# A change to a kernel

A Trainium2 kernel in Tile for eight cores. Each change is traced through the code before it is run; then its result is given, and at the end why.

## The inputs

From the reference program:

~~~python
kernel_name = 'mk_xattn_ffn_d1_seqx_r4_8832a4'
~~~

The reference program's inputs, by name, type and shape, before any split over the cores:

~~~text
x: bfloat16 [16, 128, 256]
ctx_1024: bfloat16 [16, 128, 256]
L0_xattn_w_q: bfloat16 [256, 256]
L0_xattn_b_q: bfloat16 [256]
L0_xattn_w_k: bfloat16 [256, 256]
L0_xattn_b_k: bfloat16 [256]
L0_xattn_w_v: bfloat16 [256, 256]
L0_xattn_b_v: bfloat16 [256]
L0_xattn_w_o: bfloat16 [256, 256]
L0_xattn_b_o: bfloat16 [256]
L0_ffn_W_fc: bfloat16 [1024, 256]
L0_ffn_W_proj: bfloat16 [256, 1024]
~~~

## The kernel

This version passes the check below.

~~~python
from contextlib import ExitStack
import concourse.tile as tile
from concourse import bass, mybir
from concourse.libnrt import (
    PhysicalAddress,
    get_dma_mask_from_physical,
    logical_to_physical_core_id,
)
CORES = 8
EPS = 1e-5
ALL = ("core_a", "core_b", "hbm")
def input_shard_spec():
    return {
        "x": (ALL, None, None), "ctx_1024": (ALL, None, None),
        "L0_ffn_W_fc": (ALL, None), "L0_ffn_W_proj": (None, ALL),
    }
def lif_thresholds(beta=0.9, steps=5):
    def count(y):
        mem, n = 0.0, 0
        for _ in range(steps):
            mem = beta * mem + y - (1.0 if mem > 1.0 else 0.0)
            n += mem > 1.0
        return n
    out = []
    for k in range(1, steps + 1):
        lo, hi = 0.0, 4.0
        for _ in range(80):
            mid = 0.5 * (lo + hi)
            lo, hi = (lo, mid) if count(mid) >= k else (mid, hi)
        out.append(lo)
    return out
def kernel(tc: tile.TileContext, ins: dict, outs: list) -> None:
    nc = tc.nc
    bf, f32, i32 = mybir.dt.bfloat16, mybir.dt.float32, mybir.dt.int32
    Alu, Act = mybir.AluOpType, mybir.ActivationFunctionType
    P, D, H, F, NB = 128, 256, 16, 1024, 2
    S5 = 5.0
    out = outs[0]
    with (
        tc.sbuf_pool(name="const", bufs=1) as cp,
        tc.sbuf_pool(name="work", bufs=2) as wp,
        tc.psum_pool(name="psum", bufs=1) as ps,
    ):
        ring, taken = list(range(8)), [0]
        def bank(shape, dt=f32, at=None):
            if at is None:
                at = ring.pop(0)
                ring.append(at)
            taken[0] += 1
            return ps.tile(shape, dt, name=f"s{taken[0]}", offset=2048 * at)
        def vcopy(dst, src):
            nc.vector.tensor_copy(dst, src)
        def acopy(dst, src):
            nc.scalar.copy(dst, src)
        def mm(dst, lhsT, rhs, start=True, stop=True, **kw):
            nc.tensor.matmul(dst, lhsT=lhsT, rhs=rhs, start=start, stop=stop, **kw)
        with tc.manual_schedule(), ExitStack() as ctx_stack:
            def load(name, ap, shape):
                t = cp.tile(shape, bf, name=name)
                nc.sync.dma_start(out=t[:], in_=ap)
                return t
            def wload(n):
                return load(n, ins["L0_xattn_" + n][:, :].rearrange("(c p) d -> p c d", p=P), [P, 2, D])
            x = load("x_sb", ins["x"][:, :, :].rearrange("b s d -> s b d"), [P, NB, D])
            ctx = load("ctx_sb", ins["ctx_1024"][:, :, :].rearrange("b s d -> s b d"), [P, NB, D])
            wk, wq = wload("w_k"), wload("w_q")
            wfc = load("wfc", ins["L0_ffn_W_fc"][:, :], [P, 1, D])
            wpr = load("wpr", ins["L0_ffn_W_proj"][:, :].rearrange("(c p) f -> p c f", p=P), [P, 2, P])
            wv, wo = wload("w_v"), wload("w_o")
            WS = (176, 80)
            CS = (slice(0, WS[0]), slice(WS[0], D))
            bqk = cp.tile([P, D], bf, name="bqk")
            bvo = cp.tile([P, D], bf, name="bvo")
            def bload(eng, t, i, n):
                eng.dma_start(out=t[i:i + 1, :], in_=ins["L0_xattn_" + n][:].unsqueeze(0))
            junk = cp.tile([P, D], bf, name="junk")
            nc.vector.memset(junk[:], 0.5)
            for t in (bqk, bvo):
                nc.vector.memset(t[:].bitcast(mybir.dt.uint32), 0)
            nc.vector.memset(bvo[32:33, CS[1]], 0.5)
            ident = cp.tile([P, P], bf, name="ident")
            nc.gpsimd.memset(ident[:], 1.0)
            nc.gpsimd.affine_select(
                out=ident[:], in_=ident[:], pattern=[[1, P]], compare_op=Alu.is_equal,
                fill=0.0, base=0, channel_multiplier=-1,
            )
            pidx = cp.tile([P, 1], i32, name="pidx")
            nc.gpsimd.iota(pidx[:], pattern=[[0, 1]], base=0, channel_multiplier=1)
            bload(nc.sync, bvo, 0, "b_v")
            bload(nc.sync, bvo, 1, "b_o")
            bload(nc.gpsimd, bqk, 0, "b_k")
            bload(nc.gpsimd, bqk, 1, "b_q")
            def warm(n, cols=D):
                wt = bank([P, D])
                for _ in range(n):
                    mm(wt[:, :cols], junk[:, :P], junk[:, :cols])
            warm(11)
            mhalf = cp.tile([P, 1], f32, name="mhalf")
            nc.vector.memset(mhalf[:], -0.5)
            V = cp.tile([P, NB, H, 17], bf, name="V")
            nc.vector.memset(V[:, :, :, 16:17], 1.0)
            pbit = cp.tile([P, 1], i32, name="pbit")
            nc.vector.tensor_scalar(pbit[:], pidx[:], 16, None, Alu.bitwise_and)
            mask = cp.tile([P, 2], f32, name="mask")
            nc.vector.tensor_scalar(mask[:, 1:2], pbit[:], 0.25 / 16, None, Alu.mult)
            nc.vector.tensor_scalar(mask[:, 0:1], mask[:, 1:2], -1.0, 0.25, Alu.mult, Alu.add)
            cen = cp.tile([P, 2, D], bf, name="cen")
            nc.vector.memset(cen[:], -1.0 / D)
            wmine = cp.tile([P, 4, P], bf, name="wmine")
            wall = cp.tile([P, CORES, 4 * P], bf, name="wall")
            every = [cp.tile([P, CORES - 1, D], bf, name=f"every{b}") for b in range(NB)]
            cc = ctx_stack.enter_context(tc.collective(
                replica_groups=[list(range(CORES))], shared_outs=[t[:] for t in (wall, *every)], sems=1 + NB))
            stats = cp.tile([P, NB, 6], f32, name="stats")
            mv = cp.tile([P, NB, 2], f32, name="mv")
            rstd = cp.tile([P, NB], f32, name="rstd")
            xn = cp.tile([P, NB, D], bf, name="xn")
            xc = cp.tile([P, NB, D], bf, name="xc")
            for b in range(NB):
                nc.vector.bn_stats(stats[:, b, :], x[:, b, :])
                nc.vector.bn_aggr(mv[:, b, :], stats[:, b, :])
                nc.vector.tensor_scalar(rstd[:, b:b + 1], mv[:, b, 1:2], EPS, None, Alu.add)
                nc.gpsimd.tensor_tensor(rstd[:, b:b + 1], rstd[:, b:b + 1], mhalf[:], Alu.pow)
            def norm_apply(b):
                nc.vector.tensor_scalar(
                    xn[:, b, :], x[:, b, :], mv[:, b, 0:1], rstd[:, b:b + 1], Alu.subtract, Alu.mult
                )
            def center(b):
                nc.gpsimd.tensor_scalar(xc[:, b, :], x[:, b, :], mv[:, b, 0:1], S5, Alu.subtract, Alu.mult)
            def transposed(dst, src, rs, cs, copy, at=None):
                pt = bank([P, len(cs), len(rs), P], bf, at)
                for i, c in enumerate(cs):
                    for j, r in enumerate(rs):
                        nc.tensor.transpose(pt[:, i, j, :], src[:, r, c * P:(c + 1) * P], ident[:])
                to = dst[:, cs[0]:cs[-1] + 1, rs[0] * P:(rs[-1] + 1) * P]
                if copy is None:
                    return lambda eng: eng(to, pt[:].rearrange("p c r q -> p c (r q)"))
                copy(to, pt[:].rearrange("p c r q -> p c (r q)"))
            def sq(name):
                return cp.tile([P, 2, D], bf, name=name)
            ctxT, xnT, wkT, wqT, wvT, woT, woC = (
                sq(n) for n in ("ctxT", "xnT", "wkT", "wqT", "wvT", "woT", "woC"))
            K = cp.tile([P, 2, D], bf, name="K")
            Q = cp.tile([P, 2, 2, D], bf, name="Q")
            def bsl(b):
                return slice(b * P, (b + 1) * P)
            def proj(pt, wT, actT, bias, b, c):
                mm(pt, bqk[:, c * P:(c + 1) * P], pick(bias), True, False)
                for k in range(2):
                    mm(pt, wT[:, k, c * P:(c + 1) * P], actT[:, k, bsl(b)], False, k == 1)
            def kproj(b, copy):
                kt = bank([P, 2, P])
                for c in range(2):
                    proj(kt[:, c, :], wkT, ctxT, 0, b, c)
                copy(K[:, :, bsl(b)], kt[:])
            def qproj(b, c, eng):
                qt = bank([P, P])
                proj(qt[:], wqT, xnT, 1, b, c)
                if eng == "v":
                    nc.vector.tensor_tensor(
                        Q[:, c, :, bsl(b)], qt[:].unsqueeze(1).to_broadcast([P, 2, P]),
                        mask[:].unsqueeze(2).to_broadcast([P, 2, P]), Alu.mult)
                else:
                    for i in range(2):
                        nc.scalar.mul(Q[:, c, i, bsl(b)], qt[:], mask[:, i:i + 1])
            def qproj_both(b):
                qt = bank([P, 2, P])
                for c in range(2):
                    proj(qt[:, c, :], wqT, xnT, 1, b, c)
                nc.vector.tensor_tensor(
                    Q[:, :, :, bsl(b)], qt[:].unsqueeze(2).to_broadcast([P, 2, 2, P]),
                    mask[:].unsqueeze(1).unsqueeze(3).to_broadcast([P, 2, 2, P]), Alu.mult)
            E = {}
            def scores(b, j):
                sc = bank([P, 2, 2, P])
                for c in range(2):
                    mm(sc[:, c, :, :], K[32 * j:32 * j + 32, c, bsl(b)], Q[32 * j:32 * j + 32, c, :, bsl(b)],
                       tile_position=(32 * j, 0))
                e = cp.tile([P, 2, 2, P], bf, name=f"e{b}{j}")
                nc.scalar.activation(e[:], sc[:], Act.Exp)
                E[b, j] = e
            def values():
                vt = bank([P, NB, D])
                for b in range(NB):
                    mm(vt[:, b, :], pick(0), bvo[:], True, False)
                    for k in range(2):
                        mm(vt[:, b, :], ctxT[:, k, bsl(b)], wvT[:, k, :], False, k == 1)
                nc.vector.tensor_scalar(
                    V[:, :, :, 0:16], vt[:].rearrange("p b (h e) -> p b h e", e=16), S5, None, Alu.mult)
            def pick(i, n=P, of=ident):
                return of[:, i:i + 1].to_broadcast([P, n])
            theta = cp.tile([P, 5], f32, name="theta")
            theta_eps = cp.tile([P, 5], f32, name="theta_eps")
            for k, th in enumerate(lif_thresholds()):
                nc.gpsimd.memset(theta[:, k:k + 1], th)
                nc.gpsimd.memset(theta_eps[:, k:k + 1], th * EPS * S5 * S5)
            identh = cp.tile([P, P], bf, name="identh")
            nc.gpsimd.tensor_scalar(identh[:], ident[:], 0.5, None, Alu.mult)
            mean_w = cp.tile([P, 1], bf, name="mean_w")
            nc.gpsimd.memset(mean_w[:], 1.0 / D)
            transposed(ctxT, ctx, (0, 1), (0, 1), acopy)
            transposed(wkT, wk, (0, 1), (0, 1), acopy)
            norm_apply(0)
            transposed(wqT, wq, (0, 1), (0, 1), vcopy)
            transposed(xnT, xn, (0,), (0, 1), vcopy)
            norm_apply(1)
            for c in range(2):
                nc.gpsimd.tensor_scalar(cen[:, c, c * P:(c + 1) * P], ident[:], -1.0 / D, None, Alu.add)
            kproj(0, acopy)
            qproj(0, 0, "v")
            qproj(0, 1, "a")
            transposed(xnT, xn, (1,), (0, 1), vcopy)
            kproj(1, acopy)
            wmt = bank([P, 4, P], bf)
            for k in range(2):
                nc.tensor.transpose(wmt[:, k, :], wfc[:, 0, k * P:(k + 1) * P], ident[:])
                nc.tensor.transpose(wmt[:, 2 + k, :], wpr[:, k, :], ident[:])
            vcopy(wmine[:], wmt[:])
            transposed(wvT, wv, (0, 1), (0, 1), vcopy)
            inc = cc.remote_dma_broadcast_einops(
                wall[:], wmine[:].rearrange("p k f -> p (k f)"), remote_sem=cc.sems[0], repeat="R p f -> S p R f")
            cc.wait_inc(cc.sems[0], inc, acquire=[wall[:]])
            center(0)
            center(1)
            browc = cp.tile([P, D], bf, name="browc")
            bsum = cp.tile([P, 1], f32, name="bsum")
            nc.vector.reduce_sum(bsum[:], bvo[:], axis=mybir.AxisListType.X)
            nc.gpsimd.tensor_scalar(bsum[:], bsum[:], -1.0 / D, None, Alu.mult)
            nc.gpsimd.tensor_scalar(browc[:], bvo[:], bsum[:], None, Alu.add)
            for j in range(4):
                scores(0, j)
            qproj_both(1)
            ident5 = cp.tile([P, P], bf, name="ident5")
            nc.vector.tensor_scalar(ident5[:], ident[:], S5, None, Alu.mult)
            sel = cp.tile([P, 1], bf, name="sel")
            nc.vector.tensor_tensor(sel[:], ident5[:, 1:2], ident5[:, 32:33], Alu.add)
            bo_pick = sel[:].to_broadcast([P, P])
            values()
            wct = bank([P, 2, D])
            for k in range(2):
                for r in range(2):
                    mm(wct[:, k, :], wo[:, r, k * P:(k + 1) * P], cen[:, r, :], r == 0, r == 1)
            vcopy(woC[:], wct[:])
            scores(1, 0)
            scores(1, 1)
            warm(2)
            fin = cp.tile([P, NB, D], bf, name="fin")
            atts, attTs, xcps, x2cs, x2s = {}, {}, {}, {}, {}
            rs, h2s, yss, inds = {}, {}, {}, {}
            def attend(b, half):
                    if half == 0:
                        atts[b] = wp.tile([P, 2, 2, 4, 16], bf, name="att")
                    att = atts[b]
                    at = bank([P, 2, 4, 17])
                    for jj in range(2):
                        j = 2 * half + jj
                        for c in range(2):
                            for i in range(2):
                                mm(at[:, c, 2 * jj + i, :], E[b, j][:, c, i, :], V[:, b, 8 * c + 2 * j + i, :])
                    rec = wp.tile([P, 2, 4], f32, name="rec")
                    nc.vector.reciprocal(rec[:], at[:, :, :, 16])
                    nc.vector.tensor_tensor(
                        att[:, :, half], at[:, :, :, 0:16], rec[:].unsqueeze(3).to_broadcast([P, 2, 4, 16]), Alu.mult)
            def attend_T(b, copy):
                atp = bank([P, 2, P], bf)
                attf = atts[b][:].rearrange("p c n h e -> p (c n h e)")
                for k in range(2):
                    nc.tensor.transpose(atp[:, k, :], attf[:, k * P:(k + 1) * P], ident[:])
                attT = wp.tile([P, 2, P], bf, name="attT")
                copy(attT[:], atp[:])
                attTs[b] = attT
            def center2_start(b):
                xcps[b] = [bank([P, P]) for _ in range(2)]
                for c in range(2):
                    cs = slice(c * P, (c + 1) * P)
                    mm(xcps[b][c][:], browc[:, cs], pick(1, of=ident5), True, False)
                    mm(xcps[b][c][:], xc[:, b, cs], ident[:], False, False)
            def center2(b, copies):
                x2c = wp.tile([P, 2, P], bf, name="x2c")
                for c in range(2):
                    for k in range(2):
                        mm(xcps[b][c][:], woC[:, k, c * P:(c + 1) * P], attTs[b][:, k, :], False, k == 1)
                    copies[c](x2c[:, c, :], xcps[b][c][:])
                x2cs[b] = x2c
            def variance(b):
                sqr = wp.tile([P, 2, P], bf, name="sqr")
                nc.gpsimd.tensor_tensor(sqr[:], x2cs[b][:], x2cs[b][:], Alu.mult)
                vb = bank([P, 1])
                for c in range(2):
                    mm(vb[:], sqr[:, c, :], mean_w[:], c == 0, c == 1)
                thr = wp.tile([P, 5], f32, name="thr")
                nthr = wp.tile([P, 5], f32, name="nthr")
                nc.vector.scalar_tensor_tensor(thr[:], theta[:], vb[:], theta_eps[:], Alu.mult, Alu.add)
                nc.vector.tensor_scalar(nthr[:], thr[:], -1.0, None, Alu.mult)
                return thr, nthr
            def residual(b):
                x2s[b] = bank([P, D], at=(5, 2)[b])
                mm(x2s[b][:], bo_pick, bvo[:], True, False)
                mm(x2s[b][:], ident5[:], x[:, b, :], False, False)
                for k in range(2):
                    mm(x2s[b][:], attTs[b][:, k, :], woT[:, k, :], False, False)
            hidden_units = ((0, 3), (3, 6), (6, 8))
            def hidden(b, n, eng):
                lo, hi = hidden_units[n]
                if n == 0:
                    rs[b] = wp.tile([P, 8, P], bf, name="r")
                    h2s[b] = wp.tile([P, 8, P], bf, name="h2")
                hp = bank([P, hi - lo, P])
                for f in range(lo, hi):
                    for k in range(2):
                        mm(hp[:, f - lo, :], wall[:, f, k * P:(k + 1) * P], x2cs[b][:, k, :], k == 0, k == 1)
                if eng == "v":
                    nc.vector.tensor_scalar(rs[b][:, lo:hi, :], hp[:], 0.0, None, Alu.max)
                else:
                    nc.scalar.activation(rs[b][:, lo:hi, :], hp[:], Act.Relu)
            def square(b, n):
                lo, hi = hidden_units[n]
                nc.vector.tensor_tensor(h2s[b][:, lo:hi, :], rs[b][:, lo:hi, :], rs[b][:, lo:hi, :], Alu.mult)
            def drive(b, c):
                y = bank([P, WS[c]])
                for f in range(8):
                    mm(y[:], h2s[b][:, f, :], wall[:, f, 2 * P + CS[c].start:2 * P + CS[c].stop], f == 0, f == 7)
                yss[b, c] = y
            def spikes(b, c, thr, nthr):
                ind = inds[b, c] = wp.tile([P, 5, WS[c]], bf, name=f"ind{c}")
                if c == 0:
                    shape = [P, 5, WS[0]]
                    nc.vector.tensor_tensor(
                        ind[:], yss[b, 0][:].unsqueeze(1).to_broadcast(shape),
                        thr[:].unsqueeze(2).to_broadcast(shape), Alu.is_gt)
                else:
                    for k in range(5):
                        nc.scalar.activation(ind[:, k, :], yss[b, 1][:], Act.Sign, bias=nthr[:, k:k + 1])
            def finish(b, eng):
                for n, m in enumerate((ident, identh)):
                    for k in range(5):
                        mm(x2s[b][:, CS[n]], m[:], inds[b, n][:, k, :], False, n == 1 and k == 4)
                if eng == "v":
                    nc.vector.tensor_scalar(fin[:, b, :], x2s[b][:], 0.2, None, Alu.mult)
                else:
                    nc.scalar.activation(fin[:, b, :], x2s[b][:], Act.Copy, scale=0.2)
            attend(0, 0)
            attend(0, 1)
            scores(1, 2)
            scores(1, 3)
            for at in (2, 5):
                ring.remove(at)
            evacuate = transposed(woT, wo, (0, 1), (0, 1), None, at=2)
            warm(3)
            attend(1, 0)
            attend_T(0, vcopy)
            center2_start(0)
            warm(3)
            center2(0, (acopy, acopy))
            evacuate(acopy)
            attend(1, 1)
            hidden(0, 0, "a")
            hidden(0, 1, "v")
            attend_T(1, vcopy)
            hidden(0, 2, "a")
            square(0, 0)
            center2_start(1)
            residual(0)
            square(0, 1)
            square(0, 2)
            center2(1, (acopy, acopy))
            t0 = variance(0)
            drive(0, 0)
            spikes(0, 0, *t0)
            hidden(1, 0, "a")
            hidden(1, 1, "a")
            hidden(1, 2, "a")
            drive(0, 1)
            for n in range(3):
                square(1, n)
            t1 = variance(1)
            spikes(0, 1, *t0)
            drive(1, 0)
            drive(1, 1)
            spikes(1, 0, *t1)
            spikes(1, 1, *t1)
            finish(0, "v")
            residual(1)
            finish(1, "a")
            dst = out[:, :, :].rearrange("(r b) s d -> s b r d", b=NB)
            for arm in tc.SwitchCoreId([mybir.EngineType.Pool, mybir.EngineType.SP], n=128):
                rank = arm.logical % CORES
                node = arm.logical - rank
                to = PhysicalAddress.from_phys(logical_to_physical_core_id(node))
                if rank == 0:
                    cc.wait_entry_barrier(synchronizes=[e[:] for e in every])
                    total = 0
                    for r in range(1, CORES):
                        frm = logical_to_physical_core_id(node + r)
                        total += bin(get_dma_mask_from_physical(frm, to.phys)).count("1")
                for b in range(NB):
                    if rank:
                        cc.remote_dma(
                            every[b][:, rank - 1, :], fin[:, b, :], remote_sem=cc.sems[1 + b],
                            pid=to.pnc, routing_id=to.rid,
                            dma_engine_mask=get_dma_mask_from_physical(arm.pa.phys, to.phys),
                        )
                    else:
                        nc.sync.dma_start(out=dst[:, b, 0, :], in_=fin[:, b, :])
                        cc.wait_inc(cc.sems[1 + b], total, acquire=[every[b][:]])
                        nc.sync.dma_start(out=dst[:, b, 1:, :], in_=every[b][:])
~~~

## The check

Each version is built for the chip and then run in the instruction-level simulator with its race detector on. The run must end, and the outputs must be finite and agree with the reference within bounds. A version can fail by a data race, a semaphore race, a deadlock, NaN or inf, wrong values, a read of memory that it has not written, or a refusal by the build. The simulator fills memory that was never written with NaN and refuses most reads of bytes that still belong to an earlier tile. Tile gives a tile its slot at its first write; tiles of one tag take their slots in the order in which the code first writes them, while other ready work may be reordered; a deadlock over slots is found when the kernel is built. The race detector takes semaphore waits and drains, with what follows from them, as order. Queue order serves between TensorE's matmuls and transposes, except in the row-tile case below; on another engine it does not order a compute instruction's write after an earlier compute instruction's read, whatever the distance. It also counts as data races, when nothing orders them, two engines on one PSUM bank and 32-partition quadrant, reads included; two matmuls from different row tiles of one tiling mode into one bank and quadrant; and two Pool instructions in which different Q7 cores both read or both write the same 16 partitions, the cores being counted from each operand's start partition. A wait on an engine's compute instruction covers its earlier compute instructions. Most reads of SBUF or PSUM bytes last written under another tensor's name are refused, padding included.

## Change 1, to the kernel above

~~~diff
--- before.py
+++ after.py
@@ -142,6 +142,11 @@
                 sq(n) for n in ("ctxT", "xnT", "wkT", "wqT", "wvT", "woT", "woC"))
             K = cp.tile([P, 2, D], bf, name="K")
             Q = cp.tile([P, 2, 2, D], bf, name="Q")
+            kept = {}
+            def keep(name, b, shape, dt=bf):
+                if (name, b) not in kept:
+                    kept[name, b] = cp.tile(shape, dt, name=f"{name}{b}")
+                return kept[name, b]
             def bsl(b):
                 return slice(b * P, (b + 1) * P)
             def proj(pt, wT, actT, bias, b, c):
@@ -247,9 +252,10 @@
             fin = cp.tile([P, NB, D], bf, name="fin")
             atts, attTs, xcps, x2cs, x2s = {}, {}, {}, {}, {}
             rs, h2s, yss, inds = {}, {}, {}, {}
+            recs = cp.tile([P, 2 * NB, 2, 4], f32, name="recs")
             def attend(b, half):
                     if half == 0:
-                        atts[b] = wp.tile([P, 2, 2, 4, 16], bf, name="att")
+                        atts[b] = keep("att", b, [P, 2, 2, 4, 16])
                     att = atts[b]
                     at = bank([P, 2, 4, 17])
                     for jj in range(2):
@@ -257,16 +263,16 @@
                         for c in range(2):
                             for i in range(2):
                                 mm(at[:, c, 2 * jj + i, :], E[b, j][:, c, i, :], V[:, b, 8 * c + 2 * j + i, :])
-                    rec = wp.tile([P, 2, 4], f32, name="rec")
-                    nc.vector.reciprocal(rec[:], at[:, :, :, 16])
+                    rec = recs[:, 2 * b + half]
+                    nc.vector.reciprocal(rec, at[:, :, :, 16])
                     nc.vector.tensor_tensor(
-                        att[:, :, half], at[:, :, :, 0:16], rec[:].unsqueeze(3).to_broadcast([P, 2, 4, 16]), Alu.mult)
+                        att[:, :, half], at[:, :, :, 0:16], rec.unsqueeze(3).to_broadcast([P, 2, 4, 16]), Alu.mult)
             def attend_T(b, copy):
                 atp = bank([P, 2, P], bf)
                 attf = atts[b][:].rearrange("p c n h e -> p (c n h e)")
                 for k in range(2):
                     nc.tensor.transpose(atp[:, k, :], attf[:, k * P:(k + 1) * P], ident[:])
-                attT = wp.tile([P, 2, P], bf, name="attT")
+                attT = keep("attT", b, [P, 2, P])
                 copy(attT[:], atp[:])
                 attTs[b] = attT
             def center2_start(b):
@@ -276,20 +282,20 @@
                     mm(xcps[b][c][:], browc[:, cs], pick(1, of=ident5), True, False)
                     mm(xcps[b][c][:], xc[:, b, cs], ident[:], False, False)
             def center2(b, copies):
-                x2c = wp.tile([P, 2, P], bf, name="x2c")
+                x2c = keep("x2c", b, [P, 2, P])
                 for c in range(2):
                     for k in range(2):
                         mm(xcps[b][c][:], woC[:, k, c * P:(c + 1) * P], attTs[b][:, k, :], False, k == 1)
                     copies[c](x2c[:, c, :], xcps[b][c][:])
                 x2cs[b] = x2c
-            def variance(b):
-                sqr = wp.tile([P, 2, P], bf, name="sqr")
-                nc.gpsimd.tensor_tensor(sqr[:], x2cs[b][:], x2cs[b][:], Alu.mult)
+            def variance(b, eng):
+                sqr = keep("sqr", b, [P, 2, P])
+                eng.tensor_tensor(sqr[:], x2cs[b][:], x2cs[b][:], Alu.mult)
                 vb = bank([P, 1])
                 for c in range(2):
                     mm(vb[:], sqr[:, c, :], mean_w[:], c == 0, c == 1)
-                thr = wp.tile([P, 5], f32, name="thr")
-                nthr = wp.tile([P, 5], f32, name="nthr")
+                thr = keep("thr", b, [P, 5], f32)
+                nthr = keep("nthr", b, [P, 5], f32)
                 nc.vector.scalar_tensor_tensor(thr[:], theta[:], vb[:], theta_eps[:], Alu.mult, Alu.add)
                 nc.vector.tensor_scalar(nthr[:], thr[:], -1.0, None, Alu.mult)
                 return thr, nthr
@@ -303,8 +309,8 @@
             def hidden(b, n, eng):
                 lo, hi = hidden_units[n]
                 if n == 0:
-                    rs[b] = wp.tile([P, 8, P], bf, name="r")
-                    h2s[b] = wp.tile([P, 8, P], bf, name="h2")
+                    rs[b] = keep("r", b, [P, 8, P])
+                    h2s[b] = keep("h2", b, [P, 8, P])
                 hp = bank([P, hi - lo, P])
                 for f in range(lo, hi):
                     for k in range(2):
@@ -322,7 +328,7 @@
                     mm(y[:], h2s[b][:, f, :], wall[:, f, 2 * P + CS[c].start:2 * P + CS[c].stop], f == 0, f == 7)
                 yss[b, c] = y
             def spikes(b, c, thr, nthr):
-                ind = inds[b, c] = wp.tile([P, 5, WS[c]], bf, name=f"ind{c}")
+                ind = inds[b, c] = keep(f"ind{c}_", b, [P, 5, WS[c]])
                 if c == 0:
                     shape = [P, 5, WS[0]]
                     nc.vector.tensor_tensor(
@@ -339,6 +345,41 @@
                     nc.vector.tensor_scalar(fin[:, b, :], x2s[b][:], 0.2, None, Alu.mult)
                 else:
                     nc.scalar.activation(fin[:, b, :], x2s[b][:], Act.Copy, scale=0.2)
+            LIMIT = 2.0 ** 60
+            ones = cp.tile([P, 1], bf, name="ones")
+            fits = cp.tile([P, 2, 16 * NB], bf, name="fits")
+            count = cp.tile([1, 1], f32, name="count")
+            row = cp.tile([1, 16 * NB], f32, name="row")
+            nc.gpsimd.memset(ones[:], 1.0)
+            def check_sums():
+                r = recs[:].rearrange("p a c j -> p (a c j)")
+                nc.gpsimd.tensor_scalar(fits[:, 0, :], r, LIMIT, None, Alu.is_le)
+                nc.gpsimd.tensor_scalar(fits[:, 1, :], r, 1.0 / LIMIT, None, Alu.is_ge)
+            def count_sums():
+                ct = bank([1, 16 * NB])
+                for i in range(2):
+                    mm(ct[:], ones[:], fits[:, i, :], i == 0, i == 1)
+                nc.scalar.activation(row[:], ct[:], Act.Copy, accum_out=count[:])
+            def safe_scores(b):
+                for j in range(4):
+                    sc = bank([P, 2, 2, P])
+                    for c in range(2):
+                        for i in range(2):
+                            mm(sc[:, c, i, :], Q[32 * j:32 * j + 32, c, i, bsl(b)], K[32 * j:32 * j + 32, c, bsl(b)],
+                               tile_position=(32 * j, 0))
+                    top = wp.tile([P, 2, 2], f32, name="top")
+                    nc.vector.reduce_max(top[:], sc[:], axis=mybir.AxisListType.X)
+                    sh = wp.tile([P, 2, 2, P], f32, name="sh")
+                    nc.vector.tensor_tensor(
+                        sh[:], sc[:], top[:].unsqueeze(3).to_broadcast([P, 2, 2, P]), Alu.subtract)
+                    eb = wp.tile([P, 2, 2, P], bf, name="eb")
+                    nc.scalar.activation(eb[:], sh[:], Act.Exp)
+                    et = bank([P, 2, 2, P], bf)
+                    for c in range(2):
+                        for i in range(2):
+                            nc.tensor.transpose(et[:, c, i, :], eb[:, c, i, :], ident[:])
+                    E[b, j] = wp.tile([P, 2, 2, P], bf, name=f"safe{j}")
+                    vcopy(E[b, j][:], et[:])
             attend(0, 0)
             attend(0, 1)
             scores(1, 2)
@@ -354,34 +395,56 @@
             center2(0, (acopy, acopy))
             evacuate(acopy)
             attend(1, 1)
+            check_sums()
             hidden(0, 0, "a")
             hidden(0, 1, "v")
             attend_T(1, vcopy)
             hidden(0, 2, "a")
             square(0, 0)
             center2_start(1)
-            residual(0)
+            count_sums()
             square(0, 1)
             square(0, 2)
             center2(1, (acopy, acopy))
-            t0 = variance(0)
-            drive(0, 0)
-            spikes(0, 0, *t0)
-            hidden(1, 0, "a")
-            hidden(1, 1, "a")
-            hidden(1, 2, "a")
-            drive(0, 1)
-            for n in range(3):
-                square(1, n)
-            t1 = variance(1)
-            spikes(0, 1, *t0)
-            drive(1, 0)
-            drive(1, 1)
-            spikes(1, 0, *t1)
-            spikes(1, 1, *t1)
-            finish(0, "v")
-            residual(1)
-            finish(1, "a")
+            t0 = variance(0, nc.gpsimd)
+            engines = [mybir.EngineType.PE, mybir.EngineType.Activation, mybir.EngineType.DVE]
+            counted = {e: nc.values_load(count[:].bitcast(i32), engines=[e]) for e in engines}
+            all_fit = 0x46000000
+            for safe in tc.Switch({e: n == all_fit for e, n in counted.items()}, 2):
+                if not safe:
+                    for b in range(NB):
+                        safe_scores(b)
+                        attend(b, 0)
+                        attend(b, 1)
+                        attend_T(b, vcopy)
+                        center2_start(b)
+                        center2(b, (acopy, acopy))
+                        residual(b)
+                    for n in range(3):
+                        hidden(0, n, "a")
+                        square(0, n)
+                    t = variance(0, nc.vector)
+                else:
+                    t = t0
+                    residual(0)
+                drive(0, 0)
+                spikes(0, 0, *t)
+                hidden(1, 0, "a")
+                hidden(1, 1, "a")
+                hidden(1, 2, "a")
+                drive(0, 1)
+                for n in range(3):
+                    square(1, n)
+                t1 = variance(1, nc.vector)
+                spikes(0, 1, *t)
+                drive(1, 0)
+                drive(1, 1)
+                spikes(1, 0, *t1)
+                spikes(1, 1, *t1)
+                finish(0, "v")
+                if safe:
+                    residual(1)
+                finish(1, "a")
             dst = out[:, :, :].rearrange("(r b) s d -> s b r d", b=NB)
             for arm in tc.SwitchCoreId([mybir.EngineType.Pool, mybir.EngineType.SP], n=128):
                 rank = arm.logical % CORES
~~~

### Trace

1. Hunks in order.
 - `keep` adds a dictionary of `cp` tiles named by name and batch.
 - `attend` takes `att` from `keep`, and puts its reciprocals in one `recs` tile `[P, 4, 2, 4]`.
 - `attend_T`, `center2`, `variance`, `hidden` and `spikes` move from `wp` to `keep`; `variance` gains an engine argument.
 - New tiles `ones`, `fits`, `count`, `row`; new functions `check_sums`, `count_sums` (one ring bank) and `safe_scores` (two ring banks per `j`, `wp` tags `top`, `sh`, `eb`, `safe0..3`).
 - The tail calls `check_sums` and `count_sums`, loads `count` on PE, Activation and DVE, and puts everything from `residual(0)`/`drive(0, 0)` to `finish(1, "a")` into a two-armed `tc.Switch`.

2. `keep`. The names are `att0/1`, `attT0/1`, `x2c0/1`, `sqr0/1`, `thr0/1`, `nthr0/1`, `r0/1`, `h20/1`, `ind0_0`, `ind0_1`, `ind1_0`, `ind1_1`. Does one collide with `e00`..`e13`, `every0/1` or `stats`? None is equal. The `wp` tiles had two slots each for two batches, so space hardly changes. A second call returns the same object, so a rewrite in an arm is under the same name.

3. `recs`. `rec = recs[:, 2 * b + half]` takes indices 0, 1, 2, 3 for (0,0), (0,1), (1,0), (1,1). Shape `[P, 2, 4]` matches `at[:, :, :, 16]`, and `rec.unsqueeze(3)` broadcasts to `[P, 2, 4, 16]`. Is any of the 32 columns unwritten when `check_sums` reads them? The call stands after `attend(1, 1)`, the fourth write, and the four slices cover 4 × 8 = 32 = `16 * NB`.

4. `check_sums` runs on Pool. Operands are SBUF only: `recs` in fp32, `fits` in bf16, values 1.0 or 0.0. The Trainium skill's GPSIMD page says a Pool instruction reading partitions written by a different core needs a wait; here both instructions read partitions that DVE wrote, and each core keeps its own 16. The two write different halves of `fits` from start partition 0, so no two cores meet on one block of partitions.

5. `count_sums`. `lhsT=ones[:]` is `[128, 1]`, the moving operand `[128, 32]`, the output `[1, 32]` on partition 0, in one bank. `ones` is memset before use. `start` is true at i = 0 only, so each column becomes 128 + 128 = 256. The Activation copy sums 32 columns: 8192 = 2^13. The fp32 pattern has exponent 127 + 13 = 140 = 0x8C, which shifted by 23 gives 0x46000000. That equals `all_fit`, and it is below 2^31. All terms are exact.

6. Does the extra `ct` bank break a lifetime? After `ring.remove` six banks stay, 2 and 5 being kept apart. `center2_start(1)` takes two, `ct` a third, then `center2(1)` finishes the two. `vb` follows. A bank is taken again only after six allocations, so neither open group in `xcps[1]` shares a bank with `ct`, and no `first_mm` clears their bits.

7. The branch value. `count` is written by the activation's `accum_out`, and three `values_load` calls read it, one per engine. The name is the same and the write precedes in the code; Tile supplies the waits, Activation's own included. How `tc.Switch` maps the comparison to arms is not printed. `not safe` builds arm 0 for false, and arm 1 for true, which reads consistently.

8. Which engines work inside the arms? `safe_scores`: TensorE, DVE, Activation. `attend`: TensorE, DVE. `attend_T(b, vcopy)`, `center2(b, (acopy, acopy))`, `residual`, `hidden(.., "a")`, `square`, `drive`, `spikes`, `finish`: the same three. `variance` was a Pool user; within the arms it is called with `nc.vector`. The only `nc.gpsimd` call is `t0`, placed before the branch. So no instruction lies on an engine that is not switched.

9. Arm 1, the one taken when step 5 holds: `t = t0`, then `residual(0)` in bank 5, before `finish(0)` needs it. Operands `attTs[0]` (`attT0`), `woT`, `x`, `bvo` are all written earlier. Ring use: `y(0,0)`, three `hp`, `y(0,1)`, `vb`, `y(1,0)`, `y(1,1)`. `y(0,1)` is allocated fifth, read by `spikes(0, 1)` after the sixth; the eighth is only three later. The reuse of `y(0,0)`'s bank comes at the seventh, after `spikes(0, 0)` has been issued. No circle of slots arises.
 `residual(1)` takes bank 2, whose tile `evacuate(acopy)` has read long before. `finish(0, "v")` precedes it as before.

10. Moving `variance(1)` to DVE: `sqr1` from `x2c1` twice, both SBUF from partition 0, one quadrant, so the hang condition of the Trainium skill's VectorE page does not apply. TensorE then reads `sqr1`, a tracked cross-engine edge.

11. Arm 0, built though normally not taken. `sc[q, c, i, k]` comes from `lhsT=Q[...]`, `rhs=K[...]`, both on partitions 32j..32j+31, 32 × 128. `reduce_max` over k gives `[P, 2, 2]`; `sh` has one PSUM and one SBUF input, which the PSUM page allows. The exponentials are transposed bf16 into a bf16 bank: `et[k, c, i, q]`, the layout of the original `E`. `sc` is 2 × 2 × 128 × 4 = 2048 bytes, one bank.
 Do different row tiles meet in a bank? Banks alternate: j = 0 takes r0, r1; j = 1 r2, r3; j = 2 r4, r5; j = 3 r0, r1. The second tile in r0 must wait for DVE's reads of the first, which themselves wait for its matmuls, so row tiles 0 and 3 are ordered by semaphores.

12. `wp` tags in arm 0: eight `top`, `sh`, `eb` tiles over two slots, each finished with before the next but one. `safe{j}` has two tiles for two slots. None is read outside the arm. `E`, `xcps` are rebound there, and arm 1 reads neither. `x2s`, `yss` are rebound again by arm 1 itself before use.

13. Does arm 1 inherit a stale binding? `attTs`, `x2cs`, `rs`, `h2s` point at `keep` tiles, identical in both arms. `thr0` is rewritten only in arm 0; `t0` in arm 1 holds the outer values.

14. After the branch, SP and Pool read `fin`, whose two halves are written in each arm. The wait across a join is Tile's; nothing printed contradicts it. The collective's semaphores and their increments are unchanged, since `remote_dma`, `total` and `wait_inc` are untouched.

15. Weighing. No fault was met. The riskiest new access is the per-engine load of `count` steering three instruction streams; it is closed by `nc.scalar.activation(row[:], ct[:], Act.Copy, accum_out=count[:])` standing before it, by the exact 8192, and by `variance(1, nc.vector)` keeping Pool out of the arms. What stays open is the unprinted behaviour of `tc.Switch` and `values_load`. The forecast is a pass, with a build refusal or a race at the join as the next likely.

Verdict before the run: it passes the check (chance of passing: 77 in 100).

### Result

The version passed the check.

## Why change 1 passed

A near version deadlocked:

~~~text
concourse.bass_interp.DeadlockException: Deadlock detected!
Tile attT_605 (needed by I-606, InstTensorCopy from kernel.py::52) is waiting for a slot of tag 'attT' (without tag= or offset=, a tile's tag is its name) of pool 'work' (bufs=2); all of that tag's slots are held by attT_406, attT_460.
If the tiles on a line above must be live at the same time, raise bufs= for their tag or give some of them another tag.
Core 0, ins I-614, InstMatmult from kernel.py::56 deadlocked waiting for instruction I-606, InstTensorCopy from kernel.py::52 to complete in instruction I-614
[cut]
~~~

From that version to this one (the hunks that bear on the fault; 5 others are left out):

~~~diff
--- before.py
+++ after.py
@@ -143,4 +143,9 @@
             K = cp.tile([P, 2, D], bf, name="K")
             Q = cp.tile([P, 2, 2, D], bf, name="Q")
+            kept = {}
+            def keep(name, b, shape, dt=bf):
+                if (name, b) not in kept:
+                    kept[name, b] = cp.tile(shape, dt, name=f"{name}{b}")
+                return kept[name, b]
             def bsl(b):
                 return slice(b * P, (b + 1) * P)
@@ -268,5 +273,5 @@
                 for k in range(2):
                     nc.tensor.transpose(atp[:, k, :], attf[:, k * P:(k + 1) * P], ident[:])
-                attT = wp.tile([P, 2, P], bf, name="attT")
+                attT = keep("attT", b, [P, 2, P])
                 copy(attT[:], atp[:])
                 attTs[b] = attT
@@ -406,5 +411,4 @@
             counted = {e: nc.values_load(count[:].bitcast(i32), engines=[e]) for e in engines}
             all_fit = 0x46000000
-            before = [dict(d) for d in (atts, attTs, xcps, x2cs, rs, h2s)]
             for safe in tc.Switch({e: n == all_fit for e, n in counted.items()}, 2):
                 if not safe:
@@ -423,6 +427,4 @@
                 else:
                     t = t0
-                    for d, d0 in zip((atts, attTs, xcps, x2cs, rs, h2s), before):
-                        d.update(d0)
                     residual(0)
                 drive(0, 0)
~~~

The place most easily broken is arm 0's second computation of batch values that arm 1 also needs. The tiles filled before `tc.Switch` are still live there: arm 1's `residual(0)` and `residual(1)` read `attTs[0]` and `attTs[1]`, the tiles filled before the branch. Arm 0 stands earlier in the code and calls `attend_T(b, vcopy)` again.

In the near version `attT` came from `wp` with two slots, and `d.update(d0)` pointed arm 1 back at the outer tiles. The message shows both slots held by `attT_406` and `attT_460`, with `attT_605` needed by the tensor copy I-606. The message does not name their batches, but only `attend_T` fills this tag and a tag's tiles are first written in code order. The two calls before the branch come first and arm 1 still needs both of their tiles, so the holders are the two outer tiles. A slot is freed only after the last reader, which comes later, in arm 1; so I-606 could not start, and the matmul I-614 waited for it.

Here `attT = keep("attT", b, [P, 2, P])` returns the same `cp` tile on the second call. Arm 0 overwrites that tile and asks for no third slot, and the restoring of `before` becomes unnecessary: for the `keep` tiles both arms' bindings are one object, and arm 1 does not read `xcps`, which arm 0 still rebinds. The message shows only that both slots were held; that a slot is freed after its tile's last reader is how Tile releases tiles.

Nothing of the near version reaches a chip.

The trace in hindsight. The forecast was right. Steps 2 and 13 decided it: a second `keep` call returns the same object, so arm 1 inherits the right tiles. Neither step said that the same fact avoids a slot deadlock; step 12 examined only the tags new in arm 0, and step 15 ranked the load of `count` as riskiest.

Step 8's "The only `nc.gpsimd` call is `t0`" holds only for the calls of `variance`: the two `tensor_scalar` calls of `check_sums` and the memset of `ones` are also Pool work, all before the branch, so its conclusion stands.

Steps 7 and 14 rested on unprinted handling of `values_load`, `tc.Switch` and the join; the pass shows no fault in those in the simulator, for the arm that ran, and does not settle how `tc.Switch` maps the comparison to arms. Which arm ran is not shown.

To carry over. When a switch arm recomputes tiles that a later arm reads from before the branch, count the pool slots: old tiles stay held until that later arm's readers, so the recomputation needs either the same tile or a further slot.
